# First version of a full raw-Bass pairwise bilinear kernel: hi/lo float32r matmuls, block-looped pairs, PE-based reduction and transposed output through a DRAM scratch

A Trainium2 kernel in raw Bass, reviewed for correctness before it was run.

## The reference

~~~python
import numpy as np
import jax
import jax.numpy as jnp
def _softmax(x, axis=-1):
    return jax.nn.softmax(x, axis=axis)
def _gelu(x):
    return jax.nn.gelu(x, approximate=True)
def _silu(x):
    return jax.nn.silu(x)
def _sigmoid(x):
    return jax.nn.sigmoid(x)
def _layernorm(x, axis=-1, eps=1e-05):
    m = jnp.mean(x, axis=axis, keepdims=True)
    v = jnp.var(x, axis=axis, keepdims=True)
    return (x - m) / jnp.sqrt(v + eps)
def _scatter_add(tgt, idx, src, axis=0):
    return tgt.at[idx].add(src)
def _segment_sum(src, seg, n):
    return jax.ops.segment_sum(src, seg, n)
kernel_name = 'mk_rec_standalone_d1_rec_r8_e64205'
def setup_inputs(seed: int=0):
    np.random.seed(seed)
    _w = jnp.asarray
    def _rec_inputs():
        import jax
        import jax.numpy as jnp
        _rk = jax.random.key(seed)
        r_inputs = -0.000718957 + 1.00057 * jax.random.normal(jax.random.fold_in(_rk, 1), (2048, 40, 64), jnp.float32)
        return r_inputs
    r_inputs = _rec_inputs()
    def _L0_rec_setup():
        import jax, jax.numpy as jnp
        import numpy as np
        B, N, E = (1024, 40, 64)
        P = N * (N - 1) // 2
        def _pair_indices(n):
            row, col = ([], [])
            for i in range(n - 1):
                for j in range(i + 1, n):
                    row.append(i)
                    col.append(j)
            return (np.asarray(row), np.asarray(col))
        key = jax.random.key(seed)
        k1, k2 = jax.random.split(key)
        inputs = jax.random.normal(k1, (B, N, E), dtype=jnp.float32)
        std = float(np.sqrt(2.0 / (E + E)))
        param = jax.random.normal(k2, (E, P, E), dtype=jnp.float32) * std
        return {'inputs': inputs, 'param': param}
    _L0_rec_all = _L0_rec_setup()
    _L0_rec_in = {k: v for k, v in _L0_rec_all.items() if k in ('param',)}
    del _L0_rec_all
    return {'r_inputs': r_inputs, 'L0_rec_param': _L0_rec_in['param']}
def reference(r_inputs, L0_rec_param):
    import jax
    import jax.numpy as jnp
    def _L0_rec_ref(inputs, param):
        import jax, jax.numpy as jnp
        import numpy as np
        B, N, E = (1024, 40, 64)
        P = N * (N - 1) // 2
        def _pair_indices(n):
            row, col = ([], [])
            for i in range(n - 1):
                for j in range(i + 1, n):
                    row.append(i)
                    col.append(j)
            return (np.asarray(row), np.asarray(col))
        n = inputs.shape[1]
        rowidx, colidx = _pair_indices(n)
        p = inputs[:, rowidx]
        q = inputs[:, colidx]
        out = jnp.einsum('bie,fie,bif->bi', p, param, q)
        return out[:, None, :]
    y = _L0_rec_ref(r_inputs, L0_rec_param)
    return y
_drawn_inputs = setup_inputs
def setup_inputs(seed=0):
    import zlib
    import numpy as np
    out = dict(_drawn_inputs(seed))
    spreads = {}
    factors = {}
    for name, (base, spread) in spreads.items():
        noise = np.random.default_rng([zlib.crc32(name.encode()), seed]).standard_normal(out[name].shape)
        drawn = base * np.exp(spread * noise) if base else spread * noise
        out[name] = jnp.asarray(drawn.astype(out[name].dtype))
    for name, factor in factors.items():
        out[name] = (out[name] * factor).astype(out[name].dtype)
    return out
~~~

## The kernel

A first version; none has passed the check yet.

The kernel computes, for each of the 780 pairs (n, m) and each of 2048 batch rows, the bilinear form of two feature rows with that pair's 64×64 matrix. It tiles pairs into 8×8 blocks and the batch into two halves. Operands are split into float32r high and low parts stacked over 128 partitions, and the result is multiplied by the transposed features on VectorE and summed over `e` by matmuls with a sliding one-hot `pick`. Block sums go to a DRAM scratch, are regathered in pair order, turned on TensorE and stored. All five engines are synchronised by hand with counting semaphores, and the rectangular blocks run in `Fori` loops.

~~~python
from contextlib import ExitStack
import concourse.bass as bass
from concourse import mybir
from concourse.alu_op_type import AluOpType as ALU
F32 = mybir.dt.float32
F32R = mybir.dt.float32r
ACT = mybir.ActivationFunctionType
P = 128
BLK = 8
NJ = BLK // 2
BANK = 512
HALF = 1024
NC = HALF // BANK
LAST = [(2, 6), (3, 7)]
RECT = [(j, d) for j in range(NJ) for d in range(BLK) if (j, d) not in LAST] + LAST
DIAG = [(0, 1), (0, 2), (0, 3), (0, 4), (0, 5), (0, 6), (0, 7), (1, 4), (1, 3), (1, 6), (1, 5), (1, 7),
        (2, 5), (2, 7)] + LAST
def last_use(units, what, value):
    return max([s for s, u in enumerate(units) if u[what] == value], default=-1)
def build(nc, x, w, out):
    B, N, E = x.shape
    NPAIR = w.shape[1]
    assert E * 2 == P and N % BLK == 0 and B % HALF == 0 and NPAIR == N * (N - 1) // 2
    ROWS = N // BLK
    HALVES = B // HALF
    UR, UD = len(RECT), len(DIAG)
    WJ = BLK * 2 * E
    NG = -(-NPAIR // P)
    def pair(n, m):
        return n * (2 * N - n - 1) // 2 + m - n - 1
    def row_of(half, mb):
        return half * ROWS + ROWS - 1 - mb
    def first_block(half, mb):
        return half * ROWS * (ROWS + 1) // 2 + sum(r + 1 for r in range(mb + 1, ROWS))
    def first_unit(half, mb):
        return sum(first_unit_rows(r) for _ in range(half) for r in range(ROWS)) + sum(
            first_unit_rows(r) for r in range(mb + 1, ROWS))
    def first_unit_rows(r):
        return r * UR + UD
    NK = first_block(HALVES, ROWS - 1)
    tasks, slot_tasks = [], {}
    def add_tasks(place, new):
        for i, t in new:
            slot_tasks.setdefault((place, i), []).append(len(tasks))
            tasks.append(t)
    def x_tasks(xb, half):
        return [("x", xb, half, c, j) for c in range(NC) for j in range(NJ)]
    low = {g: min(m // BLK for n in range(N) for m in range(n + 1, N) if pair(n, m) // P == g) for g in range(NG)}
    def done_groups(half, mb):
        return [(g, half) for g in sorted(low, reverse=True) if low[g] == mb]
    diag_groups = {}
    add_tasks("start", [(0, t) for t in x_tasks(ROWS - 1, 0) + x_tasks(ROWS - 2, 0)])
    for half in range(HALVES):
        if half == 0:
            new = [t for xb in range(ROWS - 3, -1, -1) for t in x_tasks(xb, 0)]
            add_tasks(("first", 0), [(1 + i // 2, t) for i, t in enumerate(new)])
        else:
            add_tasks(("first", half), [(1 + i, t) for i, t in enumerate(x_tasks(0, half))])
        for mb in range(ROWS - 1, -1, -1):
            new = x_tasks(mb + 1, half + 1) if mb + 1 < ROWS and half + 1 < HALVES else []
            groups = done_groups(half, mb + 1) if mb + 1 < ROWS else done_groups(half - 1, 0) if half else []
            diag_groups[half, mb] = groups
            assert len(groups) <= 2
            add_tasks(("diag", half, mb), [(i // 2, t) for i, t in enumerate(new)])
            new = [("out", g, h, c, 0) for g, h in groups for c in range(NC)]
            add_tasks(("diag", half, mb), [(NJ + i * NJ // len(new), t) for i, t in enumerate(new)])
    diag_groups["end"] = done_groups(HALVES - 1, 0)
    add_tasks("end", [(0, ("out", g, h, c, 0)) for g, h in diag_groups["end"] for c in range(NC)])
    task_no = {t: i for i, t in enumerate(tasks)}
    out_order = [(t[1], t[2]) for t in tasks if t[0] == "out" and t[3] == 0]
    x_order = [(t[1], t[2]) for t in tasks if t[0] == "x" and t[3:] == (0, 0)]
    def segments(g):
        runs = []
        for n in range(N):
            a, b = max(pair(n, n + 1), g * P), min(pair(n, n + 1) + N - 1 - n, (g + 1) * P)
            if a < b:
                runs.append((a - g * P, n, n + 1 + a - pair(n, n + 1), b - a))
        return runs
    def width(g):
        return min(P, NPAIR - g * P)
    with ExitStack() as ctx:
        def sb(name, shape, dt=F32):
            return ctx.enter_context(nc.sbuf_tensor(name, shape, dt))
        def sem(name):
            return ctx.enter_context(nc.semaphore(name))
        xT = sb("xT", [P, (N // 2) * HALF])
        stack = sb("stack", [P, BLK, HALF], F32R)
        w_raw = sb("w_raw", [P, 2, WJ])
        w_hi = sb("w_hi", [P, NJ, WJ], F32R)
        w_lo = sb("w_lo", [P, NJ, WJ], F32R)
        x_dup = sb("x_dup", [P, 2, HALF])
        x_nat = sb("x_nat", [P, NC, BANK // P, BLK * E])
        prod = sb("prod", [P, 4, HALF])
        o_blk = sb("o_blk", [P, BANK])
        o_pair = sb("o_pair", [P, 2, HALF])
        o_nat = sb("o_nat", [P, HALF // P, P])
        ident = sb("ident", [P, P])
        pick = sb("pick", [P, 64])
        psT = ctx.enter_context(nc.psum_tensor("psT", [P, 2, NC * BANK], F32))
        psO = ctx.enter_context(nc.psum_tensor("psO", [P, BANK], F32))
        psX = ctx.enter_context(nc.psum_tensor("psX", [P, 2, BANK], F32))
        scratch = nc.dram_tensor("scratch", [N, N, B], F32, kind="Internal").ap()
        const_zero = sem("const_zero")
        const_ready = sem("const_ready")
        x_nat_ready = [sem(f"x_nat_ready{c}") for c in range(NC)]
        turned = sem("turned")
        turn_out = sem("turn_out")
        x_dup_ready = [sem(f"x_dup_ready{i}") for i in range(2)]
        stack_hi_ready = sem("stack_hi_ready")
        stack_ready = sem("stack_ready")
        w_raw_ready = [sem(f"w_raw_ready{i}") for i in range(2)]
        w_hi_ready = sem("w_hi_ready")
        w_ready = sem("w_ready")
        t_ready = sem("t_ready")
        prod_ready = sem("prod_ready")
        sums_ready = sem("sums_ready")
        sums_out = sem("sums_out")
        scratch_ready = sem("scratch_ready")
        o_pair_ready = [sem(f"o_pair_ready{i}") for i in range(2)]
        stored = sem("stored")
        def o_pair_loads(o):
            return 16 * sum(len(segments(out_order[i][0])) for i in range(o % 2, o + 1, 2))
        block = ctx.enter_context(nc.Block())
        def rect_blocks(eng, half, mb):
            k, u, start = first_block(half, mb), first_unit(half, mb), 0
            if mb == ROWS - 1:
                yield k, u, mb - 1, True
                start = 1
            if mb - start == 1:
                yield k + start, u + start * UR, mb - 1 - start, False
            elif mb > start:
                with eng.Fori(start, mb) as i:
                    yield k + i, u + i * UR, i * -1 + (mb - 1), False
        @block.tensor
        def _(pe):
            def turn(t):
                kind, a, half, c, j = tasks[t]
                if t >= 2:
                    pe.wait_ge(turn_out, t - 1)
                if kind == "x":
                    if j == 0:
                        pe.wait_ge(x_nat_ready[c], 16 * (x_order.index((a, half)) + 1))
                    for q in range(4):
                        mm = pe.transpose(psX[:, t % 2, q * P:(q + 1) * P], x_nat[:, c, q, j * P:(j + 1) * P], ident[:, :])
                else:
                    o, n = out_order.index((a, half)), width(a)
                    if c == 0:
                        pe.wait_ge(o_pair_ready[o % 2], o_pair_loads(o))
                    for q in range(4):
                        b0 = c * BANK + q * P
                        mm = pe.transpose(psX[:, t % 2, q * n:(q + 1) * n], o_pair[0:n, o % 2, b0:b0 + P], ident[0:n, 0:n])
                mm.then_inc(turned, 1)
            def sum_group(units, first_pos, seen, last):
                for s in (first_pos, first_pos + 1):
                    j, dm = units[s]
                    for c in range(NC):
                        q = 2 * (dm % 2) + c
                        r = 8 * j + dm // 2
                        mm = pe.matmul(psO[32 * q:32 * q + 32, :], pick[:, 32 - r:64 - r],
                                       prod[:, s % 4, c * BANK:(c + 1) * BANK],
                                       start=q not in seen, stop=last and s == first_pos + 1 or last and dm % 2 == 0)
                        seen.add(q)
                if last:
                    mm.then_inc(sums_ready, 1)
            def one_block(units, k, u, place, stack_count, head):
                seen = set()
                for i in range(len(units) // 2):
                    for s in (2 * i, 2 * i + 1):
                        j, dm = units[s]
                        if all(v[0] != j for v in units[:s]):
                            pe.wait_ge(w_ready, k * NJ + (j + 1))
                        if all(v[1] != dm for v in units[:s]):
                            pe.wait_ge(stack_ready, stack_count + dm + 1)
                        if not (head and s < 2):
                            pe.wait_ge(prod_ready, u + (s - 1))
                        for c in range(NC):
                            t = psT[:, s % 2, c * BANK:(c + 1) * BANK]
                            xs = stack[:, dm, c * BANK:(c + 1) * BANK]
                            pe.matmul(t, w_hi[:, j, dm * P:(dm + 1) * P], xs, start=True, stop=False)
                            mm = pe.matmul(t, w_lo[:, j, dm * P:(dm + 1) * P], xs, start=False, stop=True)
                        mm.then_inc(t_ready, 1)
                    if i > 0:
                        if i == 1 and not head:
                            pe.wait_ge(sums_out, k)
                        sum_group(units, 2 * i - 2, seen, False)
                    elif not head:
                        sum_group(RECT, UR - 2, {0, 1, 2, 3}, True)
                    for t in slot_tasks.get((place, i), []):
                        turn(t)
            pe.wait_ge(const_ready, 4)
            for t in slot_tasks["start", 0]:
                turn(t)
            for half in range(HALVES):
                for mb in range(ROWS - 1, -1, -1):
                    count = BLK * row_of(half, mb)
                    for k, u, nb, peeled in rect_blocks(pe, half, mb):
                        one_block(RECT, k, u, ("first", half) if peeled else None, count, peeled and half == 0)
                    one_block(DIAG, first_block(half, mb) + mb, first_unit(half, mb) + mb * UR,
                              ("diag", half, mb), count, False)
            pe.wait_ge(prod_ready, first_unit(HALVES, ROWS - 1))
            sum_group(RECT, UR - 2, {0, 1, 2, 3}, True)
            for t in slot_tasks["end", 0]:
                turn(t)
        @block.vector
        def _(dve):
            dve.memset(ident[:, :], 0.0).then_inc(const_zero, 1)
            dve.memset(pick[:, :], 0.0).then_inc(const_zero, 1)
            dve.wait_ge(const_zero, 2)
            dve.memset(pick[0:64, 32:33], 1.0).then_inc(const_ready, 1)
            dve.memset(pick[64:128, 36:37], 1.0).then_inc(const_ready, 1)
            def one_block(units, u, nb):
                at = [(nb * NJ + j) * HALF for j in range(NJ)]
                if not isinstance(nb, int):
                    at = [dve.snap(a) for a in at]
                for s, (j, dm) in enumerate(units):
                    dve.wait_ge(t_ready, u + (s + 1))
                    dve.tensor_tensor(prod[:, s % 4, :], psT[:, s % 2, :],
                                      xT[:, bass.ds(at[j], HALF)], ALU.mult).then_inc(prod_ready, 1)
            for half in range(HALVES):
                for mb in range(ROWS - 1, -1, -1):
                    for k, u, nb, peeled in rect_blocks(dve, half, mb):
                        xb = ROWS - 2 if peeled else 0
                        dve.wait_ge(turn_out, task_no["x", xb, half, NC - 1, NJ - 1] + 1)
                        one_block(RECT, u, nb)
                    one_block(DIAG, first_unit(half, mb) + mb * UR, mb)
        END = float("inf")
        def stack_pos(dm):
            return max(last_use(DIAG, 1, d) for d in range(dm + 1))
        def follow(units, place, diag, k, more):
            work = []
            if more:
                work += [(last_use(units, 0, j) + 0.6, "w", j) for j in range(NJ)]
                if diag:
                    work += [(stack_pos(dm) + 0.5, "stack", dm) for dm in range(BLK)]
            work += [(2 * i + 1.8, "turn", t) for (p, i), ts in slot_tasks.items() if p == place and p for t in ts]
            work.append((1.7, "sums", 0))
            return sorted(work)
        @block.scalar
        def _(act):
            def split_w(k, u_free, j):
                act.wait_ge(w_raw_ready[j % 2], (k * 2 + (j // 2 + 1)) * 64)
                if u_free is not None:
                    act.wait_ge(t_ready, u_free)
                act.activation(w_hi[:, j, :].rearrange("p (m a e) -> p m a e", a=2, e=E),
                               w_raw[:, j % 2, :].rearrange("p (a m e) -> p m a e", a=2, e=E),
                               ACT.Copy).then_inc(w_hi_ready, 1)
            def split_x(row, u_free, dm):
                act.wait_ge(x_dup_ready[dm % 2], 32 * (BLK // 2 * row + dm // 2 + 1))
                if u_free is not None:
                    act.wait_ge(t_ready, u_free)
                act.activation(stack[:, dm, :], x_dup[:, dm % 2, :], ACT.Copy).then_inc(stack_hi_ready, 1)
            def take_turned(t):
                kind, a, half, c, j = tasks[t]
                if kind == "x":
                    if half > 0:
                        act.wait_ge(prod_ready, first_unit(half - 1, a) + first_unit_rows(a))
                    dst = xT[:, (a * NJ + j) * HALF + c * BANK:(a * NJ + j) * HALF + (c + 1) * BANK]
                    src = psX[:, t % 2, :]
                else:
                    o, n = out_order.index((a, half)), width(a)
                    if o > 0:
                        act.wait_ge(stored, 16 * o)
                    dst = o_nat[:, 4 * c:4 * c + 4, 0:n]
                    src = psX[:, t % 2, 0:4 * n].rearrange("p (q n) -> p q n", n=n)
                act.wait_ge(turned, t + 1)
                act.activation(dst, src, ACT.Copy).then_inc(turn_out, 1)
            def take_sums(k):
                act.wait_ge(sums_ready, k + 1)
                act.wait_ge(scratch_ready, k * 64)
                act.activation(o_blk[:, :], psO[:, :], ACT.Copy).then_inc(sums_out, 1)
            def one_block(units, k, u, place, diag, row, head=False, more=True):
                for pos, what, i in follow(units, place, diag, k, more):
                    if what == "w":
                        split_w(k + 1, u + (last_use(units, 0, i) + 1), i)
                    elif what == "stack":
                        split_x(row + 1, u + (last_use(units, 1, i) + 1), i)
                    elif what == "turn":
                        take_turned(i)
                    elif not head:
                        if place == ("first", 0):
                            raise AssertionError
                        take_sums(k - 1)
            turns = slot_tasks["start", 0]
            for t in turns[:8]:
                take_turned(t)
            split_w(0, None, 0)
            for t in turns[8:]:
                take_turned(t)
            for dm in range(BLK):
                split_x(0, None, dm)
            for j in range(1, NJ):
                split_w(0, None, j)
            for half in range(HALVES):
                for mb in range(ROWS - 1, -1, -1):
                    row = row_of(half, mb)
                    for k, u, nb, peeled in rect_blocks(act, half, mb):
                        one_block(RECT, k, u, ("first", half) if peeled else None, False, row, head=peeled and half == 0)
                    k = first_block(half, mb) + mb
                    one_block(DIAG, k, first_unit(half, mb) + mb * UR, ("diag", half, mb), True, row, more=k + 1 < NK)
            take_sums(NK - 1)
            for t in slot_tasks["end", 0]:
                take_turned(t)
        @block.gpsimd
        def _(pool):
            pool.wait_ge(const_zero, 2)
            pool.affine_select(out=ident[:, :], in_=ident[:, :], compare_op=ALU.not_equal, fill=1.0, base=0,
                               pattern=[[-1, P]], channel_multiplier=1).then_inc(const_ready, 2)
            def split_w(k, j, stacks_before=None):
                pool.wait_ge(w_hi_ready, k * NJ + (j + 1))
                if stacks_before is not None:
                    pool.wait_ge(stack_ready, stacks_before)
                pool.tensor_tensor(w_lo[:, j, :].rearrange("p (m a e) -> p m a e", a=2, e=E),
                                   w_raw[:, j % 2, :].rearrange("p (a m e) -> p m a e", a=2, e=E),
                                   w_hi[:, j, :].bitcast(F32).rearrange("p (m a e) -> p m a e", a=2, e=E),
                                   ALU.subtract).then_inc(w_ready, 1)
            def split_x(row, dm, slots_before=None):
                pool.wait_ge(stack_hi_ready, BLK * row + dm + 1)
                if slots_before is not None:
                    pool.wait_ge(w_ready, slots_before)
                pool.tensor_tensor(stack[64:128, dm, :], x_dup[64:128, dm % 2, :], stack[64:128, dm, :].bitcast(F32),
                                   ALU.subtract).then_inc(stack_ready, 1)
            def diag_block(k, row):
                before, slots = "w", k * NJ + NJ
                for pos, what, i in follow(DIAG, None, True, k, True):
                    if what == "w":
                        split_w(k + 1, i, BLK * (row + 1) + stacks if before == "stack" else None)
                        slots += 1
                    elif what == "stack":
                        split_x(row + 1, i, slots if before == "w" else None)
                        stacks = i + 1
                    else:
                        continue
                    before = what
            split_w(0, 0)
            for dm in range(BLK):
                split_x(0, dm, 1 if dm == 0 else None)
            for j in range(1, NJ):
                split_w(0, j, BLK if j == 1 else None)
            for half in range(HALVES):
                for mb in range(ROWS - 1, -1, -1):
                    for k, u, nb, peeled in rect_blocks(pool, half, mb):
                        for j in range(NJ):
                            split_w(k + 1, j)
                    k = first_block(half, mb) + mb
                    if k + 1 < NK:
                        diag_block(k, row_of(half, mb))
        @block.sync
        def _(sp):
            blocks = [(half, mb, nb) for half in range(HALVES) for mb in range(ROWS - 1, -1, -1)
                      for nb in list(range(mb - 1, -1, -1)) + [mb]]
            def load_w(k, j):
                half, mb, nb = blocks[k]
                if 4 * k + j >= 2:
                    sp.wait_ge(w_ready, 4 * k + j - 1)
                d0 = 2 * j + 1 if nb == mb else 0
                for a in range(2):
                    i = pair(BLK * nb + 2 * j + a, BLK * mb + d0)
                    for r in range(2):
                        sp.dma_start(w_raw[64 * r:64 * r + 64, j % 2, (a * BLK + d0) * E:(a + 1) * BLK * E],
                                     w[:, i:i + BLK - d0, :].rearrange("f i e -> f (i e)")).then_inc(w_raw_ready[j % 2], 16)
            def load_x(xb, half, c):
                o = x_order.index((xb, half))
                if o > 0:
                    pxb, ph = x_order[o - 1]
                    sp.wait_ge(turned, task_no["x", pxb, ph, c, NJ - 1] + 1)
                b0 = half * HALF + c * BANK
                sp.dma_start(x_nat[:, c, :, :],
                             x[b0:b0 + BANK, BLK * xb:BLK * xb + BLK, :].rearrange("(t p) n e -> p t (n e)", p=P)
                             ).then_inc(x_nat_ready[c], 16)
            def dup_x(row, dm):
                half, mb = row // ROWS, ROWS - 1 - row % ROWS
                if BLK * row + dm >= 2:
                    sp.wait_ge(stack_ready, BLK * row + dm - 1)
                if dm == 0:
                    sp.wait_ge(turn_out, task_no["x", mb, half, NC - 1, NJ - 1] + 1)
                a = dm % 2
                col = (NJ * mb + dm // 2) * HALF
                for r in range(2):
                    sp.dma_start(x_dup[64 * r:64 * r + 64, dm % 2, :],
                                 xT[64 * a:64 * a + 64, col:col + HALF]).then_inc(x_dup_ready[dm % 2], 16)
            def write_sums(k):
                half, mb, nb = blocks[k]
                sp.wait_ge(sums_out, k + 1)
                for q in range(4):
                    a, c = q // 2, q % 2
                    b0 = half * HALF + c * BANK
                    dst = scratch[BLK * nb:BLK * nb + BLK, BLK * mb:BLK * mb + BLK, b0:b0 + BANK]
                    sp.dma_start(dst.rearrange("n (d a) b -> n d a b", a=2)[:, :, a, :],
                                 o_blk[32 * q:32 * q + 32, :]).then_inc(scratch_ready, 16)
            def load_pairs(o, k_last):
                g, half = out_order[o]
                sp.wait_ge(scratch_ready, 64 * (k_last + 1))
                if o >= 2:
                    pg, ph = out_order[o - 2]
                    sp.wait_ge(turned, task_no["out", pg, ph, NC - 1, 0] + 1)
                for p0, n, m, cnt in segments(g):
                    sp.dma_start(o_pair[p0:p0 + cnt, o % 2, :],
                                 scratch[n, m:m + cnt, half * HALF:(half + 1) * HALF]).then_inc(o_pair_ready[o % 2], 16)
            def store(o):
                g, half = out_order[o]
                sp.wait_ge(turn_out, task_no["out", g, half, NC - 1, 0] + 1)
                sp.dma_start(out[half * HALF:(half + 1) * HALF, 0, P * g:P * g + width(g)].rearrange("(t p) i -> p t i", p=P),
                             o_nat[:, :, 0:width(g)]).then_inc(stored, 16)
            load_x(ROWS - 1, 0, 0)
            load_x(ROWS - 1, 0, 1)
            load_w(0, 0)
            load_w(0, 1)
            load_x(ROWS - 2, 0, 0)
            load_x(ROWS - 2, 0, 1)
            xs = iter(x_order[2:])
            dup_x(0, 0)
            dup_x(0, 1)
            for dm in range(2, BLK):
                dup_x(0, dm)
            load_w(0, 2)
            load_w(0, 3)
            for k, (half, mb, nb) in enumerate(blocks):
                diag, peeled = nb == mb, k == first_block(half, ROWS - 1)
                units = DIAG if diag else RECT
                place = ("diag", half, mb) if diag else ("first", half) if peeled else None
                row = row_of(half, mb)
                work = []
                if k + 1 < NK:
                    work += [(-3, "w", 0), (-3, "w", 1)]
                    work += [(last_use(units, 0, j) + 0.65, "w", j + 2) for j in range(2)]
                    if diag:
                        work += [(-2, "dup", 0), (-2, "dup", 1)]
                        work += [(stack_pos(dm) + 0.55, "dup", dm + 2) for dm in range(BLK - 2)]
                if k > 0:
                    work.append((1.75, "sums", k - 1))
                for (p, i), ts in slot_tasks.items():
                    if p == place and p:
                        for t in ts:
                            kind, g, h, c, j = tasks[t]
                            if kind == "out" and c == 1:
                                o = out_order.index((g, h))
                                early = -0.5 if mb > 0 else 1.76
                                work.append((early, "pairs", o))
                                work.append((2 * i + 1.9, "store", o))
                if nb == max(mb - 1, 0) and not diag or mb == 0:
                    if mb + 1 < ROWS and half + 1 < HALVES:
                        work += [(-1, "x", (mb + 1, half + 1, c)) for c in range(NC)]
                if diag and mb == 0 and half + 1 < HALVES:
                    work += [(50, "x", (0, half + 1, c)) for c in range(NC)]
                if k == 0:
                    for xb in range(ROWS - 3, -1, -1):
                        for c in range(NC):
                            before = task_no["x", xb + 1, 0, c, NJ - 1]
                            at = next((i for (p, i), ts in slot_tasks.items() if p == place and before in ts), -1)
                            work.append((2 * at + 1.95, "x", (xb, 0, c)))
                for pos, what, i in sorted(work, key=lambda v: v[0]):
                    if what == "w":
                        load_w(k + 1, i)
                    elif what == "dup":
                        dup_x(row + 1, i)
                    elif what == "sums":
                        write_sums(i)
                    elif what == "pairs":
                        load_pairs(i, k - 2 if pos < 1.75 else k - 1)
                    elif what == "store":
                        store(i)
                    else:
                        load_x(*i)
            write_sums(NK - 1)
            for g, h in diag_groups["end"]:
                load_pairs(out_order.index((g, h)), NK - 1)
            for g, h in diag_groups["end"]:
                store(out_order.index((g, h)))
            sp.wait_ge(stored, 16 * len(out_order))
def kernel(r_inputs, L0_rec_param):
    import numpy as np
    import concourse.bacc as bacc
    from concourse.bass_utils import run_bass_kernel_spmd
    nc = bacc.Bacc("TRN2", target_bir_lowering=False, num_devices=1)
    x = np.ascontiguousarray(r_inputs)
    w = np.ascontiguousarray(L0_rec_param)
    x_ap = nc.dram_tensor("x", x.shape, F32, kind="ExternalInput").ap()
    w_ap = nc.dram_tensor("w", w.shape, F32, kind="ExternalInput").ap()
    out_ap = nc.dram_tensor("out", (x.shape[0], 1, w.shape[1]), F32, kind="ExternalOutput").ap()
    build(nc, x_ap, w_ap, out_ap)
    r = run_bass_kernel_spmd(nc, [{"x": x, "w": w}], core_ids=[0])
    return r.results[0]["out"]
~~~

## The check

The check is the build for the chip, then a run in the instruction-level simulator with its race detector on. The run must end, and the outputs must be finite and agree with the reference within bounds. The ways it can end:

A. it passes
B. a data race: two accesses to the same memory (SBUF, PSUM or DRAM) that nothing orders, a PSUM bank conflict among them
C. a semaphore race: a wait that different increments can meet, or an increment or clear that is not ordered with a wait and can change what the wait sees
D. deadlock or hang: instructions wait on each other for ever, whether the build finds the cycle, the simulator stops, or the run times out
E. NaN or inf turns up in an output or on the way
F. wrong values: finite, but they differ from the reference by more than the check allows
G. a read of memory that was never written or still holds another tile's data, or an access out of bounds
H. the build refuses the kernel: no space, an operand or instruction that the hardware rules do not allow, or a check of the builder such as low-precision accumulation
I. the chip stops the program with an error

## The review, before the run

**Sizes.** B=2048, N=40, so ROWS=5, HALVES=2, UR=32, UD=16, NK=30 blocks and 800 units. SBUF adds up to 211,712 bytes per partition. The SBUF page of the Trainium skill leaves about 208 KiB, so it fits with about 1,200 bytes spare. PSUM uses 4+1+2 = 7 banks.

**psT and prod.** PE waits `prod_ready, u + (s - 1)` before refilling slot `s % 2`, so unit s-2 has been read. `prod` has four slots. The sums of units 2i-2 and 2i-1 are issued after unit 2i+1 and before unit 2i+2. DVE's wait on `t_ready` for unit s therefore covers the reader of s-4. UR and UD are multiples of 4, and `LAST` ends both lists, so the carried-over sum group uses slots 2 and 3 either way.

**psO.** The first two units of both lists start all four quadrants. Each start covers one 32-partition quadrant, and the zero columns of `pick` fill unused rows. PE waits `sums_out, k` before restarting. ACT waits `sums_ready` and `scratch_ready, k * 64`. `stop` is set on all four quadrants.

**Weights.** `load_w` waits `w_ready` for slot 4k+j-2. ACT waits 64 per load and the last use in `t_ready`, and Pool follows `w_hi_ready`. Diagonal blocks load partially, but block 0 is rectangular and fills both `w_raw` buffers, so no NaN is read. The dummy pair(39,39)=779 stays in range, and its result is never gathered.

**stack and x_dup.** `dup_x` waits `stack_ready` two slots back. ACT waits the last use of dm in DIAG. In the mb=0 row dm=0 is never read by PE. Its overwrite is still ordered after Pool's earlier write by `stack_ready` ≥ 8·row-1, through the DMA and `x_dup_ready`.

**xT reuse.** Half 1 overwrites block a only after `prod_ready` reaches the end of row a. For block 0 that is 400. DVE waits for x block 3 in the peeled block and block 0 afterwards.

**Turns.** Task numbers follow PE and ACT program order. PE waits `turn_out, t - 1`, and psX slots are separate banks.

**Scratch and output.** Groups finish as low = 0,0,1,1,2,3,4. Diagonal mb=1 of half 0 is k=13 and needs block 11, which is `k - 2`. The mb=0 gathers use `k - 1` after that write is issued. `stored` serialises `o_nat`. Writes and concurrent gathers touch disjoint bytes.

**Semaphores.** Every counter with partial waits has one producer engine, or DMAs whose next batch cannot start before the previous wait has been met. `const_ready` has two producers, but its wait of 4 needs both.

**Deadlock.** ACT, Pool and SP orders come from the same position keys. In DIAG both ACT and Pool run stack 0,1,2, w0, stack 3,4, w1, stack 5,6, w2, stack 7, w3. SP issues weight loads 2 and 3 and `dup_x` 2 to 7 of the next tiles 0.05 after the split that frees their buffer. Stores at 11.9 precede the ACT wait at 13.8. No cycle was found.

**Layout and numerics.** psO row 8j+4a+dm//2 equals 4n+d, matching the `n (d a) b` scratch view. All four hi/lo products are present, and the final sum is fp32.

**Doubtful places.** `write_sums` gives the DMA a destination of [8,4,512] and a source of [32,512]. Element counts and order agree, but the builder must accept unequal shapes. `affine_select(...).then_inc(const_ready, 2)` increments a compute semaphore by 2. Negative loop expressions such as `i * -1 + (mb - 1)` feed `snap` and `bass.ds`. The fp32 column tile at partition 96 is allowed by the TensorE page.

The `write_sums` DMA deserves the least trust, with the builder as the likely objector.

Chances: A 55%, B 12%, C 3%, D 6%, E 1%, F 6%, G 2%, H 14%, I 1%.

Forecast: A

## The result

The version passed the check.

## Why

One run is shown, and it passed. The reasons below come from reading the code. Every slip named here is not run.

**Product ring.** DVE writes `prod[:, s % 4, :]` after `dve.wait_ge(t_ready, u + (s + 1))`. PE issues the sum of units 2i-2 and 2i-1 after unit 2i+1 and before unit 2i+2. The `t_ready` count for unit s therefore lies behind the reader of unit s-4.

The carried-over call `sum_group(RECT, UR - 2, {0, 1, 2, 3}, True)` reads slots 2 and 3. That suits both lists, because 32 and 16 are multiples of four and both end in `LAST`. A 14-unit `DIAG` would end in slots 0 and 1, and the call would sum the wrong products.

**Shared sum bank.** Four groups are open in `psO` at once, one per 32-partition quadrant. The PSUM page of the Trainium skill says a first matmul clears bits only in its bank and the quadrants it writes. `start=q not in seen` gives each quadrant one start per block, and `pe.wait_ge(sums_out, k)` holds that start until ACT has copied the previous block. If two open groups shared a quadrant and each had its own start, the later start would clear the earlier group's bits and its partial sums could be lost.

**Refill order in diagonal blocks.** `stack_ready` and `stack_hi_ready` are counts, so tiles must be refilled in `dm` order. In `DIAG`, dm=3 is last used at position 8 and dm=4 at position 7. The maximum in `stack_pos` puts both at 8, and the sort then keeps 3 before 4. Without it, Pool would finish 4 first. PE's wait for dm=3 would then accept the wrong increment, and PE could read tile 3 before Pool had written its low part.

**Split weights.** ACT waits `t_ready` for the last use before rewriting `w_hi`. Pool writes `w_lo` only after `w_hi_ready`, so it inherits that order. `load_w` waits `w_ready` two loads back, after both readers of `w_raw`.

**Scratch.** Each scratch element is written at most once. For mb > 0 the gather waits for block k-2, which covers block k-mb-1, the last one needed. Half 0 with mb=0 has k=14 and needs block 13, so `load_pairs(i, k - 2 if pos < 1.75 else k - 1)` takes k-1. Its position 1.76 follows `write_sums` at 1.75. Waiting for k-1 before that position would make SP wait for a write it had not yet issued.

**xT reuse.** ACT waits `first_unit(half - 1, a) + first_unit_rows(a)` before overwriting block `a`. That is the end of row `a`, the last row that reads the block.

**Numbers.** `stack` holds the high part in partitions 0–63 and the low part in 64–127, against `w_hi` and `w_lo` on both halves. All four products are summed. `pick` puts the result in row 4n+d, which the scratch view expects.

The pass also shows that the build accepted the [8,4,512] against [32,512] DMA, the semaphore increment of 2 and the negative loop expression. It does not show how much error margin remains. It also does not show whether Pool's extra waits, `stacks_before` and `slots_before`, are needed.

## On a chip

The pass leaves open whether a chip rounds float32r operands as the simulator does, and so whether the high/low split keeps the same accuracy there. Nothing shown settles this. By the code, the order of accesses rests on semaphores and per-engine order rather than on timing, but no chip run is shown.

## The review in hindsight

The forecast was right. It rested on working the reuse distances out with numbers: the four-slot `prod` ring against the sum issued one pair later, the `k - 2` against `k - 1` gathers, and the common position keys of ACT, Pool and SP. The diagonal order it listed, "stack 0,1,2, w0, stack 3,4, w1, stack 5,6, w2, stack 7, w3", agrees with the keys.

It has gaps. `x_nat` reuse is never mentioned. It is closed by the wait in `load_x` on `turned` for the previous block's last task in the same `c`. The `o_pair` guard, `turned` of the output two places back, is not quoted either. Pool's extra waits are passed over.

The statement "The fp32 column tile at partition 96 is allowed by the TensorE page" claims too much. That page allows an output start at 96 but does not speak of fp32 there.

The least-trusted place, the unequal shapes in `write_sums`, proved harmless to the build. The review had already matched element count and order, which is what the values needed. The 14% on H reflected doubt about builder rules that the code could not settle.

## What to carry to other kernels

When a counting semaphore stands for a sequence of tiles, check that every producer and consumer walks the tiles in the same order, above all where last uses are not in index order. For a ring read by a delayed consumer, find the instruction whose completion proves the old reader is done, and check the carry-over across blocks of different length. Where several accumulation groups are open at once in a PSUM bank, each with its own start, check that each has its own 32-partition quadrant and exactly one start.
